# Graph layer: typed edge messages, scatter-add and a typed node update

A Trainium2 kernel in raw Bass, and a series of changes to it. Each change is traced through the code, then its result is given.

The kernel first normalises the nodes and writes one message row per node and edge type to `message_table`. A loop over `STEPS` then treats edges in groups of 512: for the first `NS` groups gathered rows meet one-hot matrices on the PE in `psS`, and the DVE adds each result into a window of `acc`. The other 132 groups go in batches of six: the PE builds edge counts in `psB`, ACT copies them to `counts`, the PE multiplies them with three bf16 planes of the table held in SBUF, and the DVE adds the sums from `psQ` into `acc`. Finished node blocks get a node matmul in `psF`, a mask by node type and a residual, and a fallback under `If(rest > 0)` redoes the work when the windows do not cover all edges. Every engine runs its own program, and counting semaphores such as `d_prod`, `d_count` and `acc_add` order them.

## The inputs

The reference program's inputs, by name, type and shape:

~~~text
x: float32 [6250, 128]
src: int32 [206250]
dst: int32 [206250]
edge_type_3: int32 [206250]
node_type_3: int32 [6250]
L0_gnn_W_e: float32 [3, 128, 128]
L0_gnn_b_e: float32 [3, 128]
L0_gnn_W_n: float32 [3, 128, 512]
L0_gnn_b_n: float32 [3, 128]
~~~

## The kernel

This version passes the check below. Parts that the changes do not touch are left out, as marked.

~~~python
import concourse.bass as bass
from concourse import mybir
from contextlib import ExitStack
F32 = mybir.dt.float32
I32 = mybir.dt.int32
BF16 = mybir.dt.bfloat16
F16 = mybir.dt.float16
ALU = mybir.AluOpType
ACT = mybir.ActivationFunctionType
AX_X = mybir.AxisListType.X
P = 128
T = 3
EPS = 1e-5
TPG = 4
GE = TPG * P
UN = 4
CHUNKS = (8, 24)
FAR = 1 << 20
PAD_TYPE = -8000000
BATCHES = 22
BG = 6
SLOTS = 6
OFF = (0, 3, 9, 11)
WID = (8, 8, 7, 9)
WS = 9
MID = 9
LEFT = 12
WG = 20
HB = 50
HH = HB // 2
HOTS = 3
MC = 7
SLOPE = 15.5
SLACK = 64
def build(nc, x, src, dst, etype, ntype, w_e, b_e, w_n, b_n, out):
    N, D = x.shape
    E = src.shape[0]
    NB = -(-N // P)
    NF = N // P
    NR = N - NF * P
    G = -(-E // GE)
    GF = E // GE
    ER = E - GF * GE
    GB = -(-G // P)
    TD = T * D
    ND = BATCHES * BG
    NS = G - ND
    GD = NS
    NQ = T * BATCHES
    NA = LEFT + NB * P + WG
    NP = D // P + T
    EW = GB * GE
    SB_ = -(-GD // P)
    DB = GD // P
    assert D == P and NR and ER and GF == G - 1 and GB == 4 and NB == MC * 7 and NB < HB
    assert 5 * EW <= T * NA and SLOTS >= GB and OFF[-1] + WS == WG and BG * WG <= 128 and T * HB * WS < 2048
    assert SLOPE * G * 1.0 <= N and DB >= 1
    table = nc.dram_tensor("message_table", [N, TD], F32, kind="Internal").ap()
    table_rows = table.rearrange("n (t d) -> (n t) d", t=T)
    D0, D1 = 1, NS - 4
    DENSE = [("build", k) for k in range(BG)]
    for q in range(1, NQ):
        for k in range(BG):
            DENSE += [("build", q * BG + k), ("prod", (q - 1) * MC + k)]
        DENSE.append(("prod", (q - 1) * MC + MC - 1))
    DENSE += [("prod", (NQ - 1) * MC + c) for c in range(MC)]
    def pieces(s):
        if s < D0 or s > D1:
            return []
        n, m = len(DENSE), D1 - D0 + 1
        return DENSE[n * (s - D0) // m:n * (s - D0 + 1) // m]
    PROD_STEP = {i: s for s in range(NS) for kind, i in pieces(s) if kind == "prod"}
    LAST = [PROD_STEP[q * MC + MC - 1] for q in range(NQ)]
    def done_in(g):
        if g < GD:
            return g
        return LAST[NQ - BATCHES + (g - GD) // BG] + 1
    READY = [max(done_in(g) for g in range(G) if SLOPE * g - SLACK <= (i + 1) * P - 1) for i in range(NB)]
    ORDER = sorted(range(NB), key=lambda i: (READY[i], i))
    FIN = []
    for i in ORDER:
        FIN.append(max(READY[i] + 1, FIN[-1] + 2 if FIN else 0))
    STEPS = FIN[-1] + 2
    ADD_S, ADD_D, THROUGH = [], [], []
    n = 0
    for s in range(STEPS):
        if s < NS:
            n += 1
            ADD_S.append(n)
        for q in range(NQ):
            if LAST[q] + 1 == s:
                n += BG
                ADD_D.append(n)
        THROUGH.append(n)
    def adds_of(s):
        return [q for q in range(NQ) if LAST[q] + 1 == s]
    def fin_at(s):
        return [j for j in range(NB) if FIN[j] == s]
    def split_step(m):
        t, c = divmod(m, MC)
        return c // 2 if t == 0 else PROD_STEP[(t * BATCHES - 1) * MC + c] + 1
    SPLIT = [split_step(m) for m in range(T * MC)]
    def splits_at(s):
        return [m for m in range(T * MC) if SPLIT[m] == s]
    with ExitStack() as ctx:
        def sb(name, shape, dt=F32):
            return ctx.enter_context(nc.sbuf_tensor(name, shape, dt))
        def sem(name):
            return ctx.enter_context(nc.semaphore(name))
        acc = sb("acc", [P, T, NA])
        nodes = acc[:, :, LEFT:LEFT + NB * P]
        flat = acc[:, :, :].rearrange("p t n -> p (t n)")
        mem = sb("mem", [P, NB * 3 * D // 2])
        planes = mem[:, :].bitcast(BF16).rearrange("p (h v d) -> p h v d", h=NB, v=3)
        rows = sb("rows", [P, SLOTS, TPG, D])
        def prep(a, k):
            return a[:, k * EW:(k + 1) * EW].rearrange("p (b j) -> p b j", b=GB)
        e_src, e_dst, e_typ = (prep(flat, k).bitcast(I32) for k in range(3))
        e_rel, e_ok = (prep(flat, k) for k in (3, 4))
        e_idx = rows[:, 0:GB, :, :].rearrange("p s u d -> p s (u d)")
        e_key = prep(mem, 0)
        e_jlo = mem[:, EW:2 * EW].rearrange("p (a b j) -> p a b j", a=2, b=2)
# ... lines 123 to 125 left out
        AB = HB * BG * WG
        JW = HB * sum(WID)
        JAT = [HB * sum(WID[:u]) for u in range(TPG)]
        arena = sb("arena", [P, AB + HOTS * JW // 2])
        counts = [arena[:, a * AB // 2:(a + 1) * AB // 2].bitcast(F16).rearrange("p (h c) -> p h c", h=HB)
                  for a in range(2)]
        jhot = arena[:, AB:AB + HOTS * JW // 2].bitcast(BF16).rearrange("p (a j) -> p a j", a=HOTS)
# ... lines 133 to 139 left out
        iota_l = sb("iota_l", [P, P], F16)
        ident = sb("ident", [P, P])
        lo = sb("lo", [P, GB])
        mid = sb("mid", [P, GB])
# ... lines 144 to 146 left out
        idx = sb("idx", [P, NS, TPG], I32)
        key = sb("key", [P, GD, TPG])
        jkey = sb("jkey", [P, ND, TPG])
        lkey = sb("lkey", [P, ND, TPG])
        col_s = sb("col_s", [1, -(-GD // 4) * 4], I32)
        col_d = sb("col_d", [1, BATCHES, 8], I32)
        flag = sb("flag", [1, 4], I32)
        we_raw = spare[:, 0:TD].rearrange("p (t i) -> p t i", t=T)
# ... lines 155 to 174 left out
        zero = sb("zero", [P, 1])
        work = sb("work", [P, 4 * TD + 8 * D])
        msg = work[:, 0:4 * TD].rearrange("p (s t) -> p s t", s=4)
        h = work[:, 4 * TD:4 * TD + 4 * D].rearrange("p (s d) -> p s d", s=4)
        hT = work[:, 4 * TD + 4 * D:4 * TD + 8 * D].rearrange("p (s d) -> p s d", s=4)
        st = [work[:, a * MC * D:(a + 1) * MC * D].rearrange("p (h d) -> p h d", h=MC) for a in range(2)]
        h_own = work[:, 4 * TD + 4 * D:4 * TD + 6 * D].rearrange("p (s d) -> p s d", s=2)
        hT_own = work[:, 4 * TD + 6 * D:4 * TD + 8 * D].rearrange("p (s d) -> p s d", s=2)
        xr = sb("xr", [P, 4, D])
        ps = [ctx.enter_context(nc.psum_tensor(f"ps{i}", [P, 512], F32)) for i in range(8)]
        psT = ps[0:2]
        psH = [ps[2], ps[3], ps[6], ps[7]]
        psE = ps[4:6]
        psC = ps[6]
        psS = ps[0:2]
        psB = ps[2:5]
        psQ = ps[5:7]
        psF = ps[7]
        edges_in = sem("edges_in")
        x_in = [sem(f"x_in{i}") for i in range(3)]
        we_in = sem("we_in")
        wn_in = sem("wn_in")
        bias_in = sem("bias_in")
        small_in = sem("small_in")
        zeroed = sem("zeroed")
# ... lines 200 to 230 left out
        grp_mm = sem("grp_mm")
        acc_add = sem("acc_add")
        m_in = [sem(f"m_in{i}") for i in range(2)]
        m_top = sem("m_top")
        m_rest = sem("m_rest")
        m_mid = sem("m_mid")
        m_low = sem("m_low")
        dhot_ok = sem("dhot_ok")
        d_build = sem("d_build")
        d_count = sem("d_count")
        d_prod = sem("d_prod")
        x_ld = [sem(f"x_ld{i}") for i in range(4)]
        o_st = [sem(f"o_st{i}") for i in range(4)]
        own_h = sem("own_h")
        own_add = sem("own_add")
        own_t = sem("own_t")
        own_st = sem("own_st")
        fin_mm = sem("fin_mm")
        fin_part = sem("fin_part")
        fin_ok = sem("fin_ok")
        fb_free = sem("fb_free")
# ... lines 252 to 268 left out
        fb_iw = arena[:, 0:TD]
        fb_one = arena[:, TD:TD + TPG * TD].rearrange("p (u w) -> p u w", u=TPG)
        fb_key = [arena[:, 5 * TD + k * TPG:5 * TD + (k + 1) * TPG] for k in range(2)]
        fb_raw = arena[:, 5 * TD + 4 * TPG:5 * TD + 7 * TPG].bitcast(I32).rearrange("p (a u) -> p a u", a=3)
        fb_idx = arena[:, 5 * TD + 3 * TPG:5 * TD + 4 * TPG].bitcast(I32)
        fb_stage = arena[:, 6 * TD:7 * TD].rearrange("p (t d) -> p t d", t=T)
        ROWS_OUT = [16 * len(range(s, NB, UN)) for s in range(UN)]
        SETS = "AAADDDADAD"
        EDGE_LOADS = 3 * (GB + 1) + 1
        CUTS = (0,) + CHUNKS + (NB,)
        def blk(i):
            return slice(i * D, (i + 1) * D)
        def act_has(i):
            return i % 2 == 0 or i < CHUNKS[1] - 3
        def set_sem(m):
            e = SETS[m]
            return turn_a if e == "A" else turn_d, SETS[:m + 1].count(e)
        def span_of(b, a, z):
            return max(a, b * P), min(z, (b + 1) * P)
        block = ctx.enter_context(nc.Block())
        @block.sync
# ... lines 290 to 313 left out
            def load_planes(m):
                t, c = divmod(m, MC)
                if m == 0:
                    sp.wait_ge(ctl_ok, 1)
                if m >= 2:
                    sp.wait_ge(m_low, m - 1)
                full = min(MC, NF - c * MC)
                at = c * MC * P
                sp.dma_start(st[m % 2][:, 0:full, :], table[at:at + full * P, t * D:(t + 1) * D]
                             .rearrange("(h p) d -> p h d", p=P)).then_inc(m_in[m % 2], 16)
                if full < MC:
                    sp.dma_start(st[m % 2][0:NR, full, :], table[NF * P:N, t * D:(t + 1) * D]).then_inc(m_in[m % 2], 16)
            def load_x(j):
                i = ORDER[j]
                if j >= 4:
                    sp.wait_ge(o_st[j % 4], 16 * (j // 4))
                n = min(P, N - i * P)
                sp.dma_start(xr[0:n, j % 4, :], x[i * P:i * P + n, :]).then_inc(x_ld[j % 4], 16)
            def store(j):
                i = ORDER[j]
                sp.wait_ge(fin_ok, j + 1)
                n = min(P, N - i * P)
                sp.dma_start(out[i * P:i * P + n, :], xr[0:n, j % 4, :]).then_inc(o_st[j % 4], 16)
# ... lines 337 to 350 left out
        def _(pool):
# ... lines 352 to 381 left out
            with pool.If(rest > 0):
                pool.wait_ge(d_prod, NQ * MC)
                pool.wait_ge(grp_mm, NS)
                pool.wait_ge(d_build, 2 * NQ * BG)
                pool.iota(fb_iw, [[1, TD]], base=1, channel_multiplier=0,
                          allow_small_or_imprecise_dtypes=True).then_inc(fb_iota, 1)
# ... lines 388 to 398 left out
        def _(pe):
            n = [0]
            def weight(a):
                if n[0] >= 2:
                    pe.wait_ge(w_c, n[0] - 1)
                pe.transpose(psT[n[0] % 2][:, 0:P], a, ident[:, :]).then_inc(w_t, 1)
                n[0] += 1
            pe.wait_ge(ident_ok, 1)
# ... lines 407 to 410 left out
            def tr(i):
                pe.wait_ge(h_ok, i + 1)
                pe.transpose(psT[i % 2][:, 0:P], h[:, i % UN, :], ident[:, :]).then_inc(h_t, 1)
            def mm(i):
                s = i % UN
                if i >= UN:
                    pe.wait_ge(tab_msg[s], i // UN)
                pe.matmul(psH[s][:, 0:TD], ones[:, :], be_3[:, :], start=True, stop=False)
                pe.wait_ge(hT_ok, i + 1)
                pe.matmul(psH[s][:, 0:TD], hT[:, s, :], weT[:, :], start=False, stop=True).then_inc(tab_mm, 1)
            def turn(m, cols):
                if m >= 2:
                    pe.wait_ge(*set_sem(m - 2))
                for u in range(TPG):
                    t = pe.transpose(psE[m % 2][:, u * P:(u + 1) * P], cols(u), ident[:, :])
                t.then_inc(turn_t, 1)
            def part(u):
                return slice(u * P, (u + 1) * P)
            pe.wait_ge(w_c, n[0])
            tr(0)
# ... lines 431 to 449 left out
            for b in range(GB):
                m = pe.matmul(psC[0:1, b * P:(b + 1) * P], lo[:, b:b + 1], ident[:, :], start=True, stop=True)
            m.then_inc(ctl_t, 1)
            pe.wait_ge(jkey_ok, 1)
            for m in range(4):
                b, a = divmod(m, 2)
                turn(2 * SB_ + m, lambda u: e_jlo[:, a, b, part(u)])
            pe.wait_ge(ok_all, 1)
            pe.matmul(psF[0:1, 0:P], all_ok[:, 0:1], ident[:, :], start=True, stop=True).then_inc(ctl_t, 1)
            def gathered(s):
                pe.wait_ge(landed[s % SLOTS], 16 * TPG * (s // SLOTS + 1))
                pe.wait_ge(hot_ok, s + 1)
                if s >= 2:
                    pe.wait_ge(acc_add, ADD_S[s - 2])
                to = psS[s % 2][:, 0:T * WG].rearrange("p (t w) -> p t w", t=T)
                for u in range(TPG):
                    m = pe.matmul(to[:, :, OFF[u]:OFF[u] + WS], rows[:, s % SLOTS, u, :],
                                  onehot[:, s % 4, u, :].rearrange("p (t w) -> p t w", t=T),
                                  start=(u == 0), stop=(u == TPG - 1), skip_group_check=True)
                m.then_inc(grp_mm, 1)
            def count(i):
                pe.wait_ge(dhot_ok, i + 1)
                for half in range(2):
                    m = 2 * i + half
                    if m >= 3:
                        pe.wait_ge(d_count, m - 2)
                    to = psB[m % 3][:, 0:HH * WG].rearrange("p (h w) -> p h w", w=WG)
                    for u in range(TPG):
                        a = JAT[u] + half * HH * WID[u]
                        t = pe.matmul(to[:, :, OFF[u]:OFF[u] + WID[u]], lhot[:, i % HOTS, u, 0:P],
                                      jhot[:, i % HOTS, a:a + HH * WID[u]],
                                      start=(u == 0), stop=(u == TPG - 1), skip_group_check=True)
                    t.then_inc(d_build, 1)
            def product(i):
                q, c = divmod(i, MC)
                if c == 0:
                    pe.wait_ge(d_count, 2 * BG * (q + 1))
                    if q >= 2:
                        pe.wait_ge(acc_add, ADD_D[q - 2])
                if q % BATCHES == 0:
                    pe.wait_ge(m_low, (q // BATCHES) * MC + c + 1)
                for e in range(MC):
                    for v in range(3):
                        m = pe.matmul(psQ[q % 2][:, 0:BG * WG], planes[:, c * MC + e, v, :],
                                      counts[q % 2][:, c * MC + e, :], start=(c + e + v == 0),
                                      stop=(c == MC - 1 and e == MC - 1 and v == 2))
                m.then_inc(d_prod, 1)
            def own_transpose(j):
                pe.wait_ge(own_h, j + 1)
                if j >= 1:
                    pe.wait_ge(fin_ok, j)
                pe.transpose(psF[:, TD:TD + P], h_own[:, j % 2, :], ident[:, :]).then_inc(own_t, 1)
            def finish(j):
                i = ORDER[j]
                pe.wait_ge(own_st, j + 1)
                pe.wait_ge(acc_add, THROUGH[READY[i]])
                pe.matmul(psF[:, 0:TD], ones[:, :], bn_3[:, :], start=True, stop=False)
                pe.matmul(psF[:, 0:TD], hT_own[:, j % 2, :], wnT[:, 0, :], start=False, stop=False)
                for t in range(T):
                    m = pe.matmul(psF[:, 0:TD], nodes[:, t, i * P:(i + 1) * P], wnT[:, 1 + t, :],
                                  start=False, stop=(t == T - 1))
                m.then_inc(fin_mm, 1)
            pe.wait_ge(w_c, n[0])
            pe.wait_ge(ctl_ok, 1)
            for s in range(STEPS):
                if s < NS:
                    gathered(s)
                for j in fin_at(s - 1):
                    finish(j)
                for j in fin_at(s):
                    own_transpose(j)
                for kind, i in pieces(s):
                    if kind == "build":
                        count(i)
                    else:
                        product(i)
            rest = pe.value_load(flag[0:1, 0:1], min_val=0, max_val=1)
            with pe.If(rest > 0):
                turns = pe.alloc_register("turns")
                pe.reg_mov(turns, 16 * TPG)
                with pe.Fori(0, G) as r:
                    pe.wait_ge(fb_land, pe.snap(turns, min_val=1))
                    pe.reg_add(turns, turns, 16 * TPG)
                    with pe.Fori(0, NB) as k:
                        pe.wait_ge(fb_hot, r * NB + (k + 1))
                        for u in range(TPG):
                            m = pe.matmul(psS[0][:, 0:TD], rows[:, 0, u, :], fb_one[:, u, :],
                                          start=(u == 0), stop=(u == TPG - 1))
                        m.then_inc(fb_mm, 1)
                with pe.Fori(0, NB) as i:
                    pe.wait_ge(fb_h, i + 1)
                    pe.transpose(psF[:, TD:TD + P], h_own[:, 0, :], ident[:, :]).then_inc(fb_t, 1)
                    pe.wait_ge(fb_hT, i + 1)
                    pe.matmul(psF[:, 0:TD], ones[:, :], bn_3[:, :], start=True, stop=False)
                    pe.matmul(psF[:, 0:TD], hT_own[:, 0, :], wnT[:, 0, :], start=False, stop=False)
                    for t in range(T):
# ... lines 546 to 549 left out
        def _(act):
# ... lines 551 to 558 left out
            def weight(o, a):
                act.wait_ge(w_t, n[0] + 1)
                act.copy(o, psT[n[0] % 2][:, 0:a]).then_inc(w_c, 1)
                n[0] += 1
            def deviations(c):
                a, b = CUTS[c], CUTS[c + 1]
                act.wait_ge(var_ok, c + 1)
                act.activation(std[:, a:b], mv[:, a:b, 1], ACT.Sqrt, bias=eps[:, 0:1]).then_inc(std_ok, 1)
            def norm(i):
                act.activation(h[:, i % UN, :], xb[:, blk(i)], ACT.Relu, scale=rstd[:, i:i + 1],
                               bias=nbias[:, i:i + 1]).then_inc(h_ok, 1)
            def copy_t(i):
                act.wait_ge(h_t, i + 1)
                if i >= 4:
                    act.wait_ge(tab_mm, i - 3)
                act.copy(hT[:, i % UN, :], psT[i % 2][:, 0:P]).then_inc(hT_ok, 1)
            def relu(i):
                act.wait_ge(tab_mm, i + 1)
                if i >= UN:
                    act.wait_ge(tab_out[i % UN], 16 * (i // UN))
                act.activation(msg[:, i % UN, :], psH[i % UN][:, 0:TD], ACT.Relu).then_inc(tab_msg[i % UN], 1)
# ... lines 580 to 586 left out
            for i in range(NB):
# ... lines 588 to 593 left out
                copy_t(i)
                if i >= 1 and act_has(i - 1):
                    relu(i - 1)
                if NB - 8 < i <= NB - 8 + SB_:
                    b = i - (NB - 8) - 1
                    a, z = span_of(b, 0, GD)
                    act.wait_ge(turn_t, b + 1)
                    act.copy(idx[:, a:z, :].rearrange("p g u -> p u g"),
# ... lines 602 to 607 left out
            for b in range(2):
                m = 2 * SB_ + 2 * b
                a, z = span_of(DB + b, GD, G)
                act.wait_ge(turn_t, m + 1)
                act.copy(jkey[:, a - GD:z - GD, :].rearrange("p g u -> p u g"),
                         psE[m % 2][:, :].rearrange("p (u g) -> p u g", u=TPG)[:, :, a - (DB + b) * P:z - (DB + b) * P]).then_inc(turn_a, 1)
            act.wait_ge(turn_t, len(SETS))
            act.wait_ge(ok_all, 1)
            act.copy(flat[:, 0:3 * EW], zero[:, 0:1].to_broadcast([P, 3 * EW])).then_inc(acc_zero, 1)
            def counted(i):
                q, k = divmod(i, BG)
                if k == 0 and q >= 2:
                    act.wait_ge(d_prod, (q - 1) * MC)
                for half in range(2):
                    m = 2 * i + half
                    act.wait_ge(d_build, m + 1)
                    act.copy(counts[q % 2][:, half * HH:(half + 1) * HH, k * WG:(k + 1) * WG],
                             psB[m % 3][:, 0:HH * WG].rearrange("p (h w) -> p h w", w=WG)).then_inc(d_count, 1)
            def split(m):
                t, c = divmod(m, MC)
                to = slice(c * MC, (c + 1) * MC)
                act.wait_ge(m_in[m % 2], 16 * sum(2 if a % MC == MC - 1 else 1 for a in range(m % 2, m + 1, 2)))
                if t >= 1:
                    act.wait_ge(d_prod, (t * BATCHES - 1) * MC + c + 1)
                act.copy(planes[:, to, 0, :], st[m % 2][:, :, :]).then_inc(m_top, 1)
                act.wait_ge(m_rest, m + 1)
                act.copy(planes[:, to, 1, :], st[m % 2][:, :, :]).then_inc(m_mid, 1)
            def own_norm(j):
                i = ORDER[j]
                act.wait_ge(x_ld[j % 4], 16 * (j // 4 + 1))
                if j >= 2:
                    act.wait_ge(own_t, j - 1)
                    act.wait_ge(own_add, j - 1)
                act.activation(h_own[:, j % 2, :], xr[:, j % 4, :], ACT.Relu, scale=rstd[:, i:i + 1],
                               bias=nbias[:, i:i + 1]).then_inc(own_h, 1)
            def own_copy(j):
                act.wait_ge(own_t, j + 1)
                if j >= 2:
                    act.wait_ge(fin_mm, j - 1)
                act.copy(hT_own[:, j % 2, :], psF[:, TD:TD + P]).then_inc(own_st, 1)
            for s in range(STEPS):
                for j in fin_at(s):
                    own_copy(j)
                for kind, i in pieces(s):
                    if kind == "build":
                        counted(i)
                for m in splits_at(s):
# ... lines 655 to 658 left out
            with act.If(rest > 0):
                act.wait_ge(d_prod, NQ * MC)
                for a in range(4):
                    act.wait_ge(o_st[a], 16 * len(range(a, NB, 4)))
# ... lines 663 to 676 left out
                def again(i, n, at):
                    act.wait_ge(fb_row, i + 1)
                    act.dma_start(xr[0:n, 0, :], x[at, :]).then_inc(fb_x, 16)
                    act.wait_ge(fb_x, i * 16 + 16)
                    act.activation(h_own[:, 0, :], xr[:, 0, :], ACT.Relu, scale=rstd[:, bass.ds(i, 1)],
                                   bias=nbias[:, bass.ds(i, 1)]).then_inc(fb_h, 1)
                    act.copy(fb_stage[:, :, :], nodes[:, :, bass.ds(i * P, P)])
                    act.wait_ge(fb_t, i + 1)
                    act.copy(hT_own[:, 0, :], psF[:, TD:TD + P]).then_inc(fb_hT, 1)
                    act.wait_ge(fb_row, i + 2)
                    act.dma_start(out[at, :], xr[0:n, 0, :]).then_inc(fb_out, 16)
                    act.wait_ge(fb_out, i * 16 + 16)
# ... lines 689 to 692 left out
        def _(dve):
            c = [0]
            def link(ins):
                c[0] += 1
                ins.then_inc(dv, 1)
                dve.wait_ge(dv, c[0])
# ... lines 699 to 706 left out
            dve.wait_ge(consts, 2)
            dve.tensor_scalar(ident[:, :], iota_p, iota_c[:, 0:1], None, ALU.is_equal).then_inc(ident_ok, 1)
            for k in range(3):
                link(dve.tensor_scalar(pick[:, k:k + 1], iota_c[0:3, 0:1], float(k), None, ALU.is_equal))
            def three_rows(b, to):
                part, top = bias_p, bias_h
                link(dve.tensor_copy(top[:, 0, :], bias[b]))
                link(dve.tensor_tensor(part[:, 0, :], bias[b], top[:, 0, :], ALU.subtract))
                link(dve.tensor_copy(top[:, 1, :], part[:, 0, :]))
                link(dve.tensor_tensor(part[:, 1, :], part[:, 0, :], top[:, 1, :], ALU.subtract))
                link(dve.tensor_copy(top[:, 2, :], part[:, 1, :]))
                link(dve.tensor_scalar(to, top[:, 0, :], pick[:, 0:1], None, ALU.mult))
                link(dve.scalar_tensor_tensor(out=to, in0=top[:, 1, :], scalar=pick[:, 1:2], in1=to,
                                              op0=ALU.mult, op1=ALU.add))
                return dve.scalar_tensor_tensor(out=to, in0=top[:, 2, :], scalar=pick[:, 2:3], in1=to,
                                                op0=ALU.mult, op1=ALU.add)
            dve.wait_ge(bias_in, 32)
            three_rows(0, be_3[:, :]).then_inc(bias_ok, 1)
            def sums(i):
                dve.bn_stats(stats[:, i % 4, :], xb[:, blk(i)]).then_inc(stat, 1)
            def moments(i):
                dve.wait_ge(stat, i + 1)
                return dve.bn_aggr(mv[:, i, :], stats[:, i % 4, :])
            def chunk_stats(a, b):
                sums(a)
                for i in range(a, b):
                    if i + 1 < b:
                        sums(i + 1)
                    m = moments(i)
                m.then_inc(var_ok, 1)
            def inverses(k):
                a, b = CUTS[k], CUTS[k + 1]
                dve.wait_ge(std_ok, k + 1)
                link(dve.reciprocal(rstd[:, a:b], std[:, a:b]))
                dve.scalar_tensor_tensor(out=nbias[:, a:b], in0=mv[:, a:b, 0], scalar=-1.0, in1=rstd[:, a:b],
                                         op0=ALU.mult, op1=ALU.mult).then_inc(norm_ok, 1)
            def relu(i):
                dve.wait_ge(tab_mm, i + 1)
                if i >= UN:
                    dve.wait_ge(tab_out[i % UN], 16 * (i // UN))
                dve.tensor_scalar(msg[:, i % UN, :], psH[i % UN][:, 0:TD], 0.0, None, ALU.max).then_inc(tab_msg[i % UN], 1)
# ... lines 748 to 762 left out
            def parts(a, u):
                return a[:, :, u * P:(u + 1) * P]
# ... lines 765 to 790 left out
            link(dve.scalar_tensor_tensor(out=e_key[:, sp_b, :], in0=e_typ[:, sp_b, :], scalar=float(WS),
                                          in1=e_rel[:, sp_b, :], op0=ALU.mult, op1=ALU.add))
            relu(j + 10)
            dve.scalar_tensor_tensor(out=e_key[:, sp_b, :], in0=e_key[:, sp_b, :], scalar=1.0, in1=e_ok[:, sp_b, :],
                                     op0=ALU.add, op1=ALU.mult).then_inc(key_ok, 1)
            j += 12
            while j < NB:
                relu(j)
                j += 2
            def take(to, b, m, a, z):
                dve.wait_ge(turn_t, m + 1)
                at = psE[m % 2][:, :].rearrange("p (u g) -> p u g", u=TPG)[:, :, a - b * P:z - b * P]
                return to.rearrange("p g u -> p u g"), at
            link(dve.tensor_scalar(e_hi, e_src[:, de_b, :], 7, None, ALU.arith_shift_right))
            dve.scalar_tensor_tensor(out=e_jlo[:, 1, :, :], in0=e_hi, scalar=-float(P), in1=e_src[:, de_b, :],
                                     op0=ALU.mult, op1=ALU.add)
            link(dve.scalar_tensor_tensor(out=e_th, in0=e_typ[:, de_b, :], scalar=float(HB), in1=e_hi,
                                          op0=ALU.mult, op1=ALU.add))
            for b in range(SB_):
                a, z = span_of(b, 0, GD)
                dve.tensor_copy(*take(key[:, a:z, :], b, SB_ + b, a, z)).then_inc(turn_d, 1)
            for u in range(TPG):
                m = dve.scalar_tensor_tensor(out=e_jlo[:, 0, :, u * P:(u + 1) * P], in0=parts(e_th, u),
                                             scalar=float(WID[u]), in1=parts(e_rel[:, de_b, :], u),
                                             op0=ALU.mult, op1=ALU.add)
            link(m)
            link(dve.scalar_tensor_tensor(out=e_jlo[:, 0, :, :], in0=e_jlo[:, 0, :, :], scalar=1.0,
                                          in1=e_ok[:, de_b, :], op0=ALU.add, op1=ALU.mult))
            dve.sem_inc(jkey_ok, 1)
            dve.wait_ge(small_in, 32)
            dve.tensor_copy(nt_f, nt_raw).then_inc(types_ok, 1)
            link(dve.scalar_tensor_tensor(out=e_ok, in0=e_typ, scalar=0.0, in1=e_ok, op0=ALU.is_lt, op1=ALU.max))
            dve.tensor_reduce(all_ok[:, :], e_ok.rearrange("p b j -> p (b j)"), AX_X, ALU.min).then_inc(ok_all, 1)
            dve.wait_ge(ctl_t, 1)
            dve.tensor_scalar(col_s[:, 0:GD], psC[0:1, 0:GD], float(LEFT), None, ALU.add)
            dve.tensor_scalar(col_d[:, :, 0:BG], psC[0:1, GD:G].rearrange("p (b k) -> p b k", k=BG), float(LEFT), None, ALU.add)
            for b in range(2):
                a, z = span_of(DB + b, GD, G)
                to, at = take(lkey[:, a - GD:z - GD, :], DB + b, 2 * SB_ + 2 * b + 1, a, z)
                dve.tensor_scalar(to, at, 1.0, None, ALU.add).then_inc(turn_d, 1)
            dve.wait_ge(ctl_t, 2)
            link(dve.tensor_reduce(rest_row[:, :], psF[0:1, 0:P], AX_X, ALU.min))
            dve.tensor_scalar(flag[:, 0:1], rest_row[:, :], -1.0, 1.0, ALU.mult, ALU.add).then_inc(ctl_ok, 1)
            dve.memset(flat[:, 3 * EW:5 * EW], 0.0).then_inc(acc_zero, 1)
            dve.wait_ge(w_c, T + T * NP + 1)
# ... lines 836 to 840 left out
            def hot(s):
                if s >= 4:
                    dve.wait_ge(grp_mm, s - 3)
                dve.tensor_tensor(onehot[:, s % 4, :, :], iota_b, key[:, s, :].unsqueeze(2).to_broadcast(shape),
                                  ALU.is_equal).then_inc(hot_ok, 1)
            cols = [dve.alloc_register(f"col{k}") for k in range(4)]
            dense_cols = [dve.alloc_register(f"dense_col{k}") for k in range(8)]
            def at_col(reg):
                return bass.ds(dve.snap(reg, min_val=0, max_val=NA - WG), WG)
            def add_to(there, sums_, count):
                if count > 1:
                    dve.wait_ge(acc_add, count - 1)
                dve.tensor_tensor(there, sums_, there, ALU.add).then_inc(acc_add, 1)
            def add(s):
                if s % 4 == 0:
                    dve.load(cols, col_s[0:1, s:s + 4])
                dve.wait_ge(grp_mm, s + 1)
                add_to(acc[:, :, at_col(cols[s % 4])], psS[s % 2][:, 0:T * WG].rearrange("p (t w) -> p t w", t=T), ADD_S[s])
            def dense_hot(i):
                q, k = divmod(i, BG)
                t, b = divmod(q, BATCHES)
                g = b * BG + k
                if i >= HOTS:
                    dve.wait_ge(d_build, 2 * (i - HOTS + 1))
                for u in range(TPG):
                    w = WID[u]
                    dve.tensor_scalar(jhot[:, i % HOTS, JAT[u]:JAT[u] + HB * w], iota_j[w][:, :],
                                      float(t * HB * w), jkey[:, g, u:u + 1], ALU.add, ALU.is_equal)
                dve.tensor_tensor(lhot[:, i % HOTS, :, :], iota_l[:, :].unsqueeze(1).to_broadcast([P, TPG, P]),
                                  lkey[:, g, :].unsqueeze(2).to_broadcast([P, TPG, P]), ALU.is_equal).then_inc(dhot_ok, 1)
            def dense_add(q):
                t, b = divmod(q, BATCHES)
                dve.load(dense_cols, col_d[0:1, b, :])
                dve.wait_ge(d_prod, (q + 1) * MC)
                for k in range(BG):
                    add_to(acc[:, t, at_col(dense_cols[k])], psQ[q % 2][:, k * WG:(k + 1) * WG], ADD_D[q] - BG + k + 1)
            def plane_rests(m):
                tt, c = divmod(m, MC)
                to = slice(c * MC, (c + 1) * MC)
                dve.wait_ge(m_top, m + 1)
                dve.tensor_tensor(st[m % 2][:, :, :], st[m % 2][:, :, :], planes[:, to, 0, :], ALU.subtract).then_inc(m_rest, 1)
                dve.wait_ge(m_mid, m + 1)
                dve.tensor_tensor(planes[:, to, 2, :], st[m % 2][:, :, :], planes[:, to, 1, :], ALU.subtract).then_inc(m_low, 1)
            def own(j):
                dve.wait_ge(own_h, j + 1)
                dve.tensor_tensor(xr[:, j % 4, :], xr[:, j % 4, :], h_own[:, j % 2, :], ALU.add).then_inc(own_add, 1)
            def finish(j):
                i = ORDER[j]
                dve.wait_ge(own_add, j + 1)
                dve.wait_ge(fin_mm, j + 1)
                for t in range(T):
                    if t:
                        dve.wait_ge(fin_part, (T - 1) * j + t)
                    dve.scalar_tensor_tensor(out=xr[:, j % 4, :], in0=psF[:, t * D:(t + 1) * D], scalar=mask[:, t, i:i + 1],
                                             in1=xr[:, j % 4, :], op0=ALU.mult, op1=ALU.add).then_inc(
                                                 fin_part if t < T - 1 else fin_ok, 1)
            dve.wait_ge(tab_mm, NB)
            hot(0)
            dve.wait_ge(acc_zero, 3)
            for s in range(STEPS):
                if s + 1 < NS:
                    hot(s + 1)
                if s < NS:
                    add(s)
                for j in fin_at(s):
                    own(j)
                for j in fin_at(s - 1):
                    finish(j)
                for kind, i in pieces(s + 1):
                    if kind == "build":
                        dense_hot(i)
                for m in splits_at(s):
                    plane_rests(m)
                for q in adds_of(s):
                    dense_add(q)
            rest = dve.value_load(flag[0:1, 0:1], min_val=0, max_val=1)
            with dve.If(rest > 0):
                dve.wait_ge(fb_iota, 1)
                wide = [P, TPG, TD]
                dve.memset(flat[:, :], 0.0).then_inc(fb_zero, 1)
                dve.wait_ge(fb_zero, 1)
                def rest_group(r):
                    dve.scalar_tensor_tensor(out=fb_idx, in0=fb_raw[:, 0, :], scalar=float(T), in1=fb_raw[:, 1, :],
                                             op0=ALU.mult, op1=ALU.add)
                    dve.scalar_tensor_tensor(out=fb_key[0], in0=fb_raw[:, 2, :], scalar=float(T), in1=fb_raw[:, 1, :],
                                             op0=ALU.mult, op1=ALU.add)
                    dve.drain()
                    dve.tensor_scalar(fb_idx, fb_idx, 0, None, ALU.max)
                    dve.tensor_scalar(fb_key[0], fb_key[0], 1.0, None, ALU.add)
                    dve.drain()
                    dve.sem_inc(fb_go, 1)
                    with dve.Fori(0, NB) as k:
                        dve.tensor_tensor(fb_one, fb_iw.unsqueeze(1).to_broadcast(wide),
                                          fb_key[0].unsqueeze(2).to_broadcast(wide), ALU.is_equal).then_inc(fb_hot, 1)
                        dve.wait_ge(fb_hot, r * NB + (k + 1))
                        dve.tensor_scalar(fb_key[1], fb_key[0], float(TD), None, ALU.subtract)
                        dve.wait_ge(fb_mm, r * NB + (k + 1))
                        there = nodes[:, :, bass.ds(k * P, P)]
                        dve.tensor_tensor(there, psS[0][:, 0:TD].rearrange("p (n t) -> p t n", t=T), there,
                                          ALU.add).then_inc(fb_add, 1)
                        dve.wait_ge(fb_add, r * NB + (k + 1))
                        dve.tensor_copy(fb_key[0], fb_key[1])
                        dve.drain()
                    dve.sem_inc(fb_free, 1)
                with dve.Fori(0, GF) as r:
                    dve.wait_ge(fb_in, r * 48 + 48)
                    rest_group(r)
                dve.memset(fb_raw[:, 0, :], 0)
# ... lines 949 to 954 left out
                with dve.Fori(0, NB) as i:
                    dve.wait_ge(fb_h, i + 1)
                    dve.tensor_tensor(xr[:, 0, :], xr[:, 0, :], h_own[:, 0, :], ALU.add).then_inc(fb_xh, 1)
                    dve.wait_ge(fb_xh, i + 1)
                    dve.wait_ge(fb_fin, i + 1)
                    for t in range(T):
                        if t:
                            dve.wait_ge(fb_part, i * (T - 1) + t)
                        dve.scalar_tensor_tensor(out=xr[:, 0, :], in0=psF[:, t * D:(t + 1) * D],
                                                 scalar=mask[:, t, bass.ds(i, 1)], in1=xr[:, 0, :],
                                                 op0=ALU.mult, op1=ALU.add).then_inc(fb_part if t < T - 1 else fb_row, 1)
_INS = ["x", "src", "dst", "edge_type_3", "node_type_3", "L0_gnn_W_e", "L0_gnn_b_e", "L0_gnn_W_n", "L0_gnn_b_n"]
def kernel(**inputs):
# ... lines 968 to 973 left out
    for name in _INS:
        a = _np.ascontiguousarray(inputs[name])
        arrays[f"in_{name}_dram"] = a
        args.append(nc.dram_tensor(f"in_{name}_dram", a.shape, _mybir.dt.from_np(a.dtype), kind="ExternalInput").ap())
    shape = _np.shape(inputs["x"])
    out = nc.dram_tensor("out_dram", shape, _mybir.dt.float32, kind="ExternalOutput").ap()
    build(nc, *args, out)
    r = _run(nc, [arrays], core_ids=[0])
    return r.results[0]["out_dram"]
~~~

## The check

Each version is built for the chip and then run in the instruction-level simulator with its race detector on. The run must end, and the outputs must be finite and agree with the reference within bounds. A version can fail by a data race (a PSUM bank conflict among them), a semaphore race, a deadlock, NaN or inf, wrong values, a read of memory that it has not written, or a refusal by the build. The simulator fills memory that was never written with NaN and refuses most reads of bytes that still belong to an earlier tile.

## Change 1, to the kernel above

This one passes the check and is taken as given; some later changes start from it.

~~~diff
--- before.py
+++ after.py
@@ -239,6 +239,8 @@
         d_build = sem("d_build")
         d_count = sem("d_count")
         d_prod = sem("d_prod")
+        d_sum = sem("d_sum")
+        d_turn = sem("d_turn")
         x_ld = [sem(f"x_ld{i}") for i in range(4)]
         o_st = [sem(f"o_st{i}") for i in range(4)]
         own_h = sem("own_h")
~~~

## Change 2, on top of change 1

~~~diff
--- before.py
+++ after.py
@@ -74,7 +74,7 @@
     def done_in(g):
         if g < GD:
             return g
-        return LAST[NQ - BATCHES + (g - GD) // BG] + 1
+        return LAST[NQ - BATCHES + (g - GD) // BG] + 3
     READY = [max(done_in(g) for g in range(G) if SLOPE * g - SLACK <= (i + 1) * P - 1) for i in range(NB)]
     ORDER = sorted(range(NB), key=lambda i: (READY[i], i))
     FIN = []
@@ -88,12 +88,16 @@
             n += 1
             ADD_S.append(n)
         for q in range(NQ):
-            if LAST[q] + 1 == s:
+            if LAST[q] + 3 == s:
                 n += BG
                 ADD_D.append(n)
         THROUGH.append(n)
+    def sums_of(s):
+        return [q for q in range(NQ) if LAST[q] + 1 == s]
+    def turns_of(s):
+        return [q for q in range(NQ) if LAST[q] + 2 == s]
     def adds_of(s):
-        return [q for q in range(NQ) if LAST[q] + 1 == s]
+        return [q for q in range(NQ) if LAST[q] + 3 == s]
     def fin_at(s):
         return [j for j in range(NB) if FIN[j] == s]
     def split_step(m):
@@ -181,6 +185,7 @@
         h_own = work[:, 4 * TD + 4 * D:4 * TD + 6 * D].rearrange("p (s d) -> p s d", s=2)
         hT_own = work[:, 4 * TD + 6 * D:4 * TD + 8 * D].rearrange("p (s d) -> p s d", s=2)
         xr = sb("xr", [P, 4, D])
+        slots = sb("slots", [BG * WG, 2, D])
         ps = [ctx.enter_context(nc.psum_tensor(f"ps{i}", [P, 512], F32)) for i in range(8)]
         psT = ps[0:2]
         psH = [ps[2], ps[3], ps[6], ps[7]]
@@ -487,15 +492,20 @@
                 if c == 0:
                     pe.wait_ge(d_count, 2 * BG * (q + 1))
                     if q >= 2:
-                        pe.wait_ge(acc_add, ADD_D[q - 2])
+                        pe.wait_ge(d_sum, q - 1)
                 if q % BATCHES == 0:
                     pe.wait_ge(m_low, (q // BATCHES) * MC + c + 1)
                 for e in range(MC):
-                    for v in range(3):
-                        m = pe.matmul(psQ[q % 2][:, 0:BG * WG], planes[:, c * MC + e, v, :],
-                                      counts[q % 2][:, c * MC + e, :], start=(c + e + v == 0),
-                                      stop=(c == MC - 1 and e == MC - 1 and v == 2))
+                    m = pe.matmul(psQ[q % 2][0:BG * WG, 0:3 * D], counts[q % 2][:, c * MC + e, :],
+                                  planes[:, c * MC + e, :, :].rearrange("p v d -> p (v d)"), start=(c + e == 0),
+                                  stop=(c == MC - 1 and e == MC - 1))
                 m.then_inc(d_prod, 1)
+            def turn_slots(q):
+                pe.wait_ge(d_sum, q + 1)
+                if q >= 2:
+                    pe.wait_ge(acc_add, ADD_D[q - 2])
+                pe.transpose(psQ[q % 2][:, 3 * D:3 * D + BG * WG], slots[:, q % 2, :],
+                             ident[0:BG * WG, 0:BG * WG]).then_inc(d_turn, 1)
             def own_transpose(j):
                 pe.wait_ge(own_h, j + 1)
                 if j >= 1:
@@ -520,7 +530,14 @@
                     finish(j)
                 for j in fin_at(s):
                     own_transpose(j)
-                for kind, i in pieces(s):
+                for kind, i in pieces(s)[:1]:
+                    if kind == "build":
+                        count(i)
+                    else:
+                        product(i)
+                for q in turns_of(s):
+                    turn_slots(q)
+                for kind, i in pieces(s)[1:]:
                     if kind == "build":
                         count(i)
                     else:
@@ -873,9 +890,16 @@
             def dense_add(q):
                 t, b = divmod(q, BATCHES)
                 dve.load(dense_cols, col_d[0:1, b, :])
+                dve.wait_ge(d_turn, q + 1)
+                for k in range(BG):
+                    add_to(acc[:, t, at_col(dense_cols[k])], psQ[q % 2][:, 3 * D + k * WG:3 * D + (k + 1) * WG],
+                           ADD_D[q] - BG + k + 1)
+            def dense_sum(q):
                 dve.wait_ge(d_prod, (q + 1) * MC)
-                for k in range(BG):
-                    add_to(acc[:, t, at_col(dense_cols[k])], psQ[q % 2][:, k * WG:(k + 1) * WG], ADD_D[q] - BG + k + 1)
+                if q >= 2:
+                    dve.wait_ge(d_turn, q - 1)
+                dve.tensor_reduce(slots[:, q % 2, :], psQ[q % 2][0:BG * WG, 0:3 * D].rearrange("p (v d) -> p d v", v=3),
+                                  AX_X, ALU.add).then_inc(d_sum, 1)
             def plane_rests(m):
                 tt, c = divmod(m, MC)
                 to = slice(c * MC, (c + 1) * MC)
@@ -913,6 +937,8 @@
                         dense_hot(i)
                 for m in splits_at(s):
                     plane_rests(m)
+                for q in sums_of(s):
+                    dense_sum(q)
                 for q in adds_of(s):
                     dense_add(q)
             rest = dve.value_load(flag[0:1, 0:1], min_val=0, max_val=1)
~~~

The change swaps `product`'s matmul operands, sums the three planes into `slots`, transposes them back into the same `psQ` bank, and adds them two steps later. Two things are to be checked: whether `product`'s wait on `d_sum` keeps its writes clear of `dense_add`'s reads in that bank, and whether `turn_slots` never transposes into a bank whose accumulation group is open.

`DENSE` holds 858 pieces, and the first piece of `product` for `q` stands fifteen places after the last of `q - 2` (fourteen for the last `q`, which has no builds beside it). The asserts keep `G` within 385 to 404, so 249 to 268 steps share the pieces, and fifteen places make 4.35 to 4.69 steps (fourteen make 4.06 to 4.37). `product` opens `q` four or five steps after `LAST[q - 2]`, as the rounding in `pieces` falls. `pe.wait_ge(d_sum, q - 1)` covers `dense_sum(q - 2)`, at DVE step `LAST[q - 2] + 1`. `dense_add(q - 2)` is the last call of step `LAST[q - 2] + 3`. Where the gap is four, `hot(s)`, `ADD_S[s - 2]` and `dense_hot` for `pieces(s)` all come earlier on the DVE. Nothing holds `product` back from columns 0 to 383 while `dense_add` reads from 384 up; for even `q` the bank is `ps[5]`. The Trainium skill's PSUM page counts disjoint columns of one bank as a collision.

`turn_slots(q)` stands at `LAST[q] + 2`, after that bank's group closed at `LAST[q]` and before `q + 2` opens it; `q + 1` uses the other bank. That place holds, but the first leaves a race.

Verdict: it fails with a data race.

Result: the version failed with a data race.

~~~text
PsumBankConflict: PSUM bank conflict (core 0): PE WRITE(ps5) and the earlier DVE READ(ps5) both use PSUM bank 5, partitions 0-31, and nothing orders them: the earlier instruction is DVE instruction #419 and engine PE is only synchronized with DVE instructions through #413. Two engines may not access one 2048-byte PSUM bank within the same 32-partition quadrant at the same time, reads included and whether or not their bytes overlap (here partitions 0-127 on DVE and 0-119 on PE): the bank is one single-ported RAM per partition and the hardware does not arbitrate. On trn2 the NEFF runs to completion and NRT reports TRAINIUM_NC_ERROR_TYPE_PSUM_COLLISION (NRT_EXEC_COMPLETED_WITH_ERR, code 1004), a colliding read can return corrupted data and a colliding Activation or DVE write is mostly dropped; measured for every pairing of a PE write, an Activation read or write and a DVE read or write in one block, clean across quadrants and across banks. Order the two with a semaphore wait, or put them on different banks. (neuron-cc's scheduler fences such pairs, in a pass concourse does not run; Tile serializes the accesses to each PSUM bank.)
[cut]
~~~

## Change 3, on top of change 1

~~~diff
--- before.py
+++ after.py
@@ -74,7 +74,7 @@
     def done_in(g):
         if g < GD:
             return g
-        return LAST[NQ - BATCHES + (g - GD) // BG] + 1
+        return LAST[NQ - BATCHES + (g - GD) // BG] + 3
     READY = [max(done_in(g) for g in range(G) if SLOPE * g - SLACK <= (i + 1) * P - 1) for i in range(NB)]
     ORDER = sorted(range(NB), key=lambda i: (READY[i], i))
     FIN = []
@@ -88,12 +88,16 @@
             n += 1
             ADD_S.append(n)
         for q in range(NQ):
-            if LAST[q] + 1 == s:
+            if LAST[q] + 3 == s:
                 n += BG
                 ADD_D.append(n)
         THROUGH.append(n)
+    def sums_of(s):
+        return [q for q in range(NQ) if LAST[q] + 1 == s]
+    def turns_of(s):
+        return [q for q in range(NQ) if LAST[q] + 2 == s]
     def adds_of(s):
-        return [q for q in range(NQ) if LAST[q] + 1 == s]
+        return [q for q in range(NQ) if LAST[q] + 3 == s]
     def fin_at(s):
         return [j for j in range(NB) if FIN[j] == s]
     def split_step(m):
@@ -181,6 +185,7 @@
         h_own = work[:, 4 * TD + 4 * D:4 * TD + 6 * D].rearrange("p (s d) -> p s d", s=2)
         hT_own = work[:, 4 * TD + 6 * D:4 * TD + 8 * D].rearrange("p (s d) -> p s d", s=2)
         xr = sb("xr", [P, 4, D])
+        slots = sb("slots", [BG * WG, 2, D])
         ps = [ctx.enter_context(nc.psum_tensor(f"ps{i}", [P, 512], F32)) for i in range(8)]
         psT = ps[0:2]
         psH = [ps[2], ps[3], ps[6], ps[7]]
@@ -491,11 +496,16 @@
                 if q % BATCHES == 0:
                     pe.wait_ge(m_low, (q // BATCHES) * MC + c + 1)
                 for e in range(MC):
-                    for v in range(3):
-                        m = pe.matmul(psQ[q % 2][:, 0:BG * WG], planes[:, c * MC + e, v, :],
-                                      counts[q % 2][:, c * MC + e, :], start=(c + e + v == 0),
-                                      stop=(c == MC - 1 and e == MC - 1 and v == 2))
+                    m = pe.matmul(psQ[q % 2][0:BG * WG, 0:3 * D], counts[q % 2][:, c * MC + e, :],
+                                  planes[:, c * MC + e, :, :].rearrange("p v d -> p (v d)"), start=(c + e == 0),
+                                  stop=(c == MC - 1 and e == MC - 1))
                 m.then_inc(d_prod, 1)
+            def turn_slots(q):
+                pe.wait_ge(d_sum, q + 1)
+                if q >= 2:
+                    pe.wait_ge(acc_add, ADD_D[q - 2])
+                pe.transpose(psQ[q % 2][:, 3 * D:3 * D + BG * WG], slots[:, q % 2, :],
+                             ident[0:BG * WG, 0:BG * WG]).then_inc(d_turn, 1)
             def own_transpose(j):
                 pe.wait_ge(own_h, j + 1)
                 if j >= 1:
@@ -520,7 +530,14 @@
                     finish(j)
                 for j in fin_at(s):
                     own_transpose(j)
-                for kind, i in pieces(s):
+                for kind, i in pieces(s)[:1]:
+                    if kind == "build":
+                        count(i)
+                    else:
+                        product(i)
+                for q in turns_of(s):
+                    turn_slots(q)
+                for kind, i in pieces(s)[1:]:
                     if kind == "build":
                         count(i)
                     else:
@@ -873,9 +890,16 @@
             def dense_add(q):
                 t, b = divmod(q, BATCHES)
                 dve.load(dense_cols, col_d[0:1, b, :])
+                dve.wait_ge(d_turn, q + 1)
+                for k in range(BG):
+                    add_to(acc[:, t, at_col(dense_cols[k])], psQ[q % 2][:, 3 * D + k * WG:3 * D + (k + 1) * WG],
+                           ADD_D[q] - BG + k + 1)
+            def dense_sum(q):
                 dve.wait_ge(d_prod, (q + 1) * MC)
-                for k in range(BG):
-                    add_to(acc[:, t, at_col(dense_cols[k])], psQ[q % 2][:, k * WG:(k + 1) * WG], ADD_D[q] - BG + k + 1)
+                if q >= 2:
+                    dve.wait_ge(d_turn, q - 1)
+                dve.tensor_reduce(slots[:, q % 2, :], psQ[q % 2][0:BG * WG, 0:3 * D].rearrange("p (v d) -> p d v", v=3),
+                                  AX_X, ALU.add).then_inc(d_sum, 1)
             def plane_rests(m):
                 tt, c = divmod(m, MC)
                 to = slice(c * MC, (c + 1) * MC)
@@ -913,6 +937,8 @@
                         dense_hot(i)
                 for m in splits_at(s):
                     plane_rests(m)
+                for q in sums_of(s):
+                    dense_sum(q)
                 for q in adds_of(s):
                     dense_add(q)
             rest = dve.value_load(flag[0:1, 0:1], min_val=0, max_val=1)
~~~

The change swaps `product`'s matmul operands, reduces the planes into `slots`, transposes them back into `psQ`, and delays `dense_add` by two steps, keeping `product`'s `acc_add` wait. Two things are to be checked: whether the waits on `d_sum`, `d_turn` and `acc_add` can all be met in each engine's program order, and whether `dense_add` reads each group's sums from the columns where `turn_slots` puts them.

Write L for `LAST[q]`. The PE ends `product` for `q` at step L, issues `turn_slots(q)` at L + 2 and opens `q + 2` at L + 4 or later: its first piece stands fifteen places later among the 858 (fourteen for the last batch), spread over 249 to 268 steps. The DVE issues `dense_sum(q)` at L + 1 and `dense_add(q)` at L + 3. So `d_prod` comes from L, `d_sum` from L + 1, `d_turn` from L + 2, and `ADD_D[q]` for `q + 2` from L + 3; the waits on `q - 2` reach back further. Each waiter stands in a later step than its signal. Elsewhere PE step s needs DVE step s - 1 (`hot(s)`), and DVE step s needs PE step s (`grp_mm`). No circle closes, and `product` for `q + 2` writes the bank only after `dense_add(q)` has read it.

With `counts` stationary, `product` gives row `k * WG + w` and 384 columns, plane by feature. `dense_sum` adds the three planes into `slots`, 120 rows of 128. The transpose puts row c at column 384 + c, ending at 504 of 512. `dense_add` reads `3 * D + k * WG`, and `counted` filled `k * WG:(k + 1) * WG` for group `k`, so the columns agree.

Verdict: it passes the check.

Result: the version passed the check.

## Change 4, on top of change 3

~~~diff
--- before.py
+++ after.py
@@ -502,8 +502,6 @@
                 m.then_inc(d_prod, 1)
             def turn_slots(q):
                 pe.wait_ge(d_sum, q + 1)
-                if q >= 2:
-                    pe.wait_ge(acc_add, ADD_D[q - 2])
                 pe.transpose(psQ[q % 2][:, 3 * D:3 * D + BG * WG], slots[:, q % 2, :],
                              ident[0:BG * WG, 0:BG * WG]).then_inc(d_turn, 1)
             def own_transpose(j):
~~~

The change removes from `turn_slots` the wait on `acc_add` for `ADD_D[q - 2]`, leaving its wait on `d_sum`. Two things are to be checked: whether an earlier wait on the same engine already places the transpose into `psQ[q % 2]` after the reads by `dense_add(q - 2)`, and whether `slots[:, q % 2, :]` holds the sums of `q` until the transpose has read it.

For `q >= 2`, `product` executes `pe.wait_ge(acc_add, ADD_D[q - 2])` before its piece with `c == 0`. That count is reached by the sixth and last `add_to` of `dense_add(q - 2)`, and each `add_to` waits for the count before its own, so all six reads of columns 384 to 503 are then over. `turn_slots(q)` is issued at step `LAST[q] + 2`, two steps after the last piece of the same `q`, hence behind that wait on the PE. The Trainium skill's TensorE page says that matmuls start and complete in program order, and a transpose is a matmul. The deleted line asked for a count already seen.

`slots` has two places. `dense_sum(q)` fills place `q % 2` and raises `d_sum` to `q + 1`, for which the transpose waits. `dense_sum(q + 1)` writes the other place. The next writer of the first is `dense_sum(q + 2)`, whose `dve.wait_ge(d_turn, q - 1)` then asks for `q + 1`. Only `turn_slots` raises `d_turn`, once per `q` in order, so that value means the transpose of `q` has read its sums.

Verdict: it passes the check.

Result: the version passed the check.
